# A change to a kernel

A Trainium2 kernel in raw Bass. Each change is traced through the code before it is run; then its result is given, and at the end why.

## The inputs

From the reference program:

~~~python
kernel_name = 'mk_conv_attn_hybrid_d2_conv_nhwc128_8b78d5'
~~~

The reference program's inputs, by name, type and shape:

~~~text
x: float32 [4, 32, 128, 128]
L0_conv_key_w: float32 [1, 16, 16, 9, 2]
L0_conv_key_skip_w: float32 [1, 16]
L0_conv_key_skip_b: float32 [16]
L0_conv_query_w: float32 [1, 16, 16, 9, 2]
L0_conv_query_skip_w: float32 [1, 16]
L0_conv_query_skip_b: float32 [16]
L0_conv_value_w: float32 [1, 16, 16, 9, 2]
L0_conv_value_skip_w: float32 [1, 16]
L0_conv_value_skip_b: float32 [16]
L0_conv_proj_w: float32 [16, 1, 32, 17, 2]
L0_conv_proj_skip_w: float32 [16, 1]
L0_conv_proj_skip_b: float32 [1]
L0_conv_norm1_g: float32 [1]
L0_conv_norm1_b: float32 [1]
L0_conv_attn_norm_g: float32 [1]
L0_conv_attn_norm_b: float32 [1]
L0_conv_norm2_g: float32 [1]
L0_conv_norm2_b: float32 [1]
L0_conv_mixer_w1: float32 [1, 1, 32, 17, 2]
L0_conv_mixer_skip_w1: float32 [1, 1]
L0_conv_mixer_skip_b1: float32 [1]
L0_conv_mixer_norm_g1: float32 [1]
L0_conv_mixer_norm_b1: float32 [1]
L0_conv_mixer_w2: float32 [1, 1, 32, 17, 2]
L0_conv_mixer_skip_w2: float32 [1, 1]
L0_conv_mixer_skip_b2: float32 [1]
L0_conv_mixer_norm_g2: float32 [1]
L0_conv_mixer_norm_b2: float32 [1]
L0_conv_mixer_out_g: float32 [1]
L0_conv_mixer_out_b: float32 [1]
L1_attn_rotation_params: float32 [16384]
L1_attn_entangle_params: float32 [16384]
L1_attn_Wq: float32 [128, 128]
L1_attn_Wk: float32 [128, 128]
L1_attn_Wv: float32 [128, 128]
L1_ffn_router_w: float32 [128, 8]
L1_ffn_router_b: float32 [8]
L1_ffn_expert_w: float32 [8, 128, 128]
L1_ffn_expert_b: float32 [8, 128]
~~~

## The kernel

This version passes the check below. Parts that the changes do not touch are left out, as marked.

~~~python
from contextlib import ExitStack
import numpy as np
import concourse.bass as bass
from concourse import mybir
F32 = mybir.dt.float32
F32R = mybir.dt.float32r
F16 = mybir.dt.float16
ALU = mybir.AluOpType
ACT = mybir.ActivationFunctionType
AX = mybir.AxisListType
P = 128
NB, NT, NH, NW = 4, 32, 128, 128
# ... lines 13 to 55 left out
    low = np.zeros((ROWS, K17))
# ... lines 57 to 59 left out
    low[0, 0] = 1
# ... lines 61 to 103 left out
        self.before, self.per = self.n, per
# ... lines 105 to 119 left out
def memory(nc, ctx, where):
# ... lines 121 to 149 left out
        m.rows, m.cols, m.batch, m.low, m.var = tab('rows', FM), tab('cols', FM), tab('batch'), tab('low'), tab('var')
# ... lines 151 to 276 left out
    with ExitStack() as l2:
        m.lnH = sb(l2, "normed_high", [P, RING, GRP, P], F16)
        m.lnL = sb(l2, "normed_low", [P, RING, GRP, P], F16)
        m.ln = sb(l2, "normed", [P, 4, GRP, D])
# ... lines 281 to 291 left out
def stage_tokens(nc, held, m, ins, const):
    s = semaphores(nc, held, "tokens", "dft tables x0 x1 x2 x3 weights cleared scalars v sums averaged added rooted split "
                                       "first copied spread picked fixed high low second evicted wready wturned wcopied")
# ... lines 295 to 312 left out
    with nc.Block() as block:
# ... lines 314 to 341 left out
        def _(act):
# ... lines 343 to 386 left out
            for lo, hi in chunks:
# ... lines 388 to 391 left out
                e.then_inc(s.high, 1)
# ... lines 393 to 447 left out
        def _(vec):
# ... lines 449 to 488 left out
            def low(i):
                lo, hi = chunks[i]
                vec.wait_ge(s.high, i + 1)
                for b in range(NB):
                    t = slice(NT * b, NT * b + NT)
                    e = vec.scalar_tensor_tensor(out=m.h33L[:, t, lo:hi], in0=m.half33[:, t, lo:hi], scalar=m.col[:, 16 + b:17 + b],
                                                 in1=m.h33H[:, t, lo:hi], op0=ALU.mult, op1=ALU.subtract)
                e.then_inc(s.low, 1)
# ... lines 497 to 551 left out
def stage_modes(nc, held, m):
    s = semaphores(nc, held, "modes", "v modes weights high turned copied gram upper lower spread")
# ... lines 554 to 558 left out
    with nc.Block() as block:
        @block.vector
        def _(vec):
# ... lines 562 to 583 left out
            vec.drain().then_inc(s.high, 1)
# ... lines 585 to 664 left out
        def _(pe):
            pe.wait_ge(s.high, 1)
# ... lines 667 to 942 left out
def stage_inverse(nc, held, m, kind, mix=None, ins=None):
    s = semaphores(nc, held, "inverse_" + kind, "in0 in1 in2 in3 v sized rooted total scaled turned high low first bhigh "
# ... lines 945 to 1002 left out
    with nc.Block() as block:
# ... lines 1004 to 1042 left out
        def _(pe):
            def first(q):
                if q == 0:
                    pe.wait_ge(s.high, len(COEF_BANKS))
# ... lines 1047 to 1079 left out
            for r, xs in enumerate(COEF_BANKS):
                if r >= 6:
                    pe.wait_ge(s.high, r - 5)
# ... lines 1083 to 1099 left out
        def _(act):
# ... lines 1101 to 1126 left out
            for r, xs in enumerate(COEF_BANKS):
                act.wait_ge(s.turned, r + 1)
                n = len(xs)
                act.activation(m.coefH[:, :, xs[0]:xs[0] + n], turned(r), ACT.Copy, scale=up[0:FM] if kind == 'proj' else 1.0).then_inc(s.high, 1)
# ... lines 1131 to 1155 left out
        def _(vec):
# ... lines 1157 to 1219 left out
            for r, xs in enumerate(COEF_BANKS):
                vec.wait_ge(s.high, r + 1)
                n = len(xs)
                dst, high = (t[:, :, xs[0]:xs[0] + n] for t in (m.coefL, m.coefH))
                vec.scalar_tensor_tensor(out=dst, in0=turned(r), scalar=up[0:FM] if kind == 'proj' else 1.0, in1=high,
# ... lines 1225 to 1570 left out
def turn_at(n, low):
    return {2: 2 + 2 * low, 3: 10 + low, 4: 21 + low}.get(n, (n - 4) * KT + 14 + 2 * low)
def norm_at(n, i):
    return {1: i // 2 - 1, 2: 6 + i, 3: 14 + i, 4: 24 + i}.get(n, (n - 4) * KT + 18 + 2 * i)
def norms_at(n):
    return {1: 1, 2: 12, 3: 20, 4: 30}.get(n, (n - 4) * KT + 28)
# ... lines 1577 to 1595 left out
def stage_attention(nc, held, m, ins, f):
    s = semaphores(nc, held, "attn", "scored inner outer high low valued left_a left_b split prepared pool_v turned "
# ... lines 1598 to 1617 left out
    with nc.Block() as block:
        @block.tensor
        def _(pe):
# ... lines 1621 to 1636 left out
            def values(t):
                c, k = divmod(t, KT)
                par = c // QN % 2
                pe.wait_ge(s.high, t + 1)
# ... lines 1641 to 1705 left out
            def turn_next(t):
                pe.wait_ge(f.normed, t + 1)
# ... lines 1708 to 1770 left out
        def _(act):
# ... lines 1772 to 1783 left out
            def normed_next(t):
# ... lines 1785 to 1788 left out
                e.then_inc(f.normed, 1)
            def high_next(t):
                act.wait_ge(f.turned, t + 1)
                act.copy(m.lnH[:, t], banked(m, t % 2)).then_inc(f.high, 1)
# ... lines 1793 to 1832 left out
        def _(vec):
# ... lines 1834 to 1936 left out
            def low_next(t):
                vec.wait_ge(f.high, t + 1)
# ... lines 1939 to 1958 left out
            for t in range(STEPS):
# ... lines 1960 to 1963 left out
                vec.tensor_copy(m.wH[:, t % DEEP, :], m.wt[:, t % 2, :]).then_inc(s.high, 1)
                if k == LEAD - 2 and c:
                    leave(c - 1)
                vec.wait_ge(s.high, t + 1)
# ... lines 1968 to 2031 left out
            for _ in row_variance(vec, chain, m, LAST, f.factor):
                pass
            steps = gate_algebra(vec, chain, m, f, 0, [0])
            next(steps)
            vec.wait_ge(f.rooted, 2)
            row_shift(vec, chain, m, LAST, f.factor)
            for _ in steps:
                pass
        @block.gpsimd
        def _(pool):
            done = 0
            def after(e):
                nonlocal done
                done += 1
                e.then_inc(s.pool_v, 1)
                pool.wait_ge(s.pool_v, done)
            def prepare(n, i):
                if n >= 2 * QN and i == 0:
                    pool.wait_ge(s.valued, KT * QN * (n // QN - 1))
                par, g = n // QN % 2, i // 4
                img, tile = n * PERQ + 4 * g, n % QN * PERQ + 4 * g
                cols = slice(0, D - 1)
                x, t = m.b[:, img:img + 4, cols], m.centred[:, g, :, cols]
                high, low = m.vH[:, par, tile:tile + 4, cols], m.vL[:, par, tile:tile + 4, cols]
                if i % 4 == 0:
                    after(pool.tensor_tensor(t, x, over(m.fk[:, 0, img:img + 4], 2, D - 1), ALU.subtract))
                elif i % 4 == 1:
                    after(pool.tensor_tensor(t, t, over(m.fk[:, 1, img:img + 4], 2, D - 1), ALU.mult))
                elif i % 4 == 2:
                    after(pool.tensor_copy(high, t))
                else:
                    pool.tensor_tensor(low, t, high, ALU.subtract).then_inc(s.prepared, 1)
                    pool.wait_ge(s.prepared, 2 * n + g if n else 1)
            def split(c, i):
                h, part = i // 2, slice(i // 2 * 512, i // 2 * 512 + 512)
                if i == 0 and c:
                    _, filled, _, u = side(('result', c - 1, 2))
                    pool.wait_ge(filled, u + 1)
                if i % 2 == 0:
                    pool.wait_ge((s.left_a, s.left_b)[h], c + 1)
                    after(pool.tensor_copy(m.oH[:, part], m.oS[:, part]))
                else:
                    pool.tensor_tensor(m.oL[:, part], m.oS[:, part], m.oH[:, part], ALU.subtract).then_inc(s.split, 1)
            for i in range(4):
                prepare(0, i)
            pool.wait_ge(s.prepared_v, 1)
            for n in range(1, QN + 1):
                for i in range(8):
                    prepare(n, i)
            pool.memset(m.bias, 0.0).then_inc(f.cleared, 1)
            for c in range(1, CHUNKS):
                for k in range(KT):
                    if c == CHUNKS - 1 and k == 4:
                        pool.wait_ge(s.low, c * KT + k + 1)
                        pool.memset(m.ln[:, :, :, D - 1:D], 1.0).then_inc(f.ones, 1)
                    if k < 4:
                        pool.wait_ge(s.low, c * KT + k + 1)
                        split(c - 1, k)
                    if c + QN < CHUNKS and 4 <= k < 12:
                        pool.wait_ge(s.low, c * KT + k + 1)
                        prepare(c + QN, k - 4)
            for i in range(4):
                split(CHUNKS - 1, i)
        @block.sync
        def _(sp):
            for c in range(CHUNKS):
                sp.wait_ge(s.norms, 2 * c + 2)
                if c >= 2:
                    sp.wait_ge(s.scored, KT * (c - 1))
                for src, dst in ((m.rowH, m.qH), (m.rowL, m.qL)):
                    sp.dma_start(dst[D - 1:D, c % 2, :].rearrange("p (i t) -> p i t", i=PERQ), src[:, c % 4, :])\
                        .then_inc(row[c % 2], 16)
                if c == 2:
                    with nc.allow_non_contiguous_dma(reason="weights of the experts, once"):
                        sp.dma_start(m.w8[:, 0:EC].rearrange("p (e c) -> p e c", e=EXPERTS),
                                     ins['L1_ffn_expert_w'].rearrange("e d c -> d e c")).then_inc(f.loaded, 16)
                        sp.dma_start(m.w8[:, EC:], ins['L1_ffn_router_w']).then_inc(f.loaded, 16)
                        sp.wait_ge(f.cleared, 1)
                        sp.dma_start(m.bias[D - 1:D, 0:EC].rearrange("p (e c) -> p e c", e=EXPERTS),
                                     ins['L1_ffn_expert_b'].unsqueeze(0)).then_inc(f.biased, 16)
                        sp.dma_start(m.bias[D - 1:D, EC:], ins['L1_ffn_router_b'].unsqueeze(0)).then_inc(f.biased, 16)
BATCHES = [3, 5, 8, 8, 8]
RING = 16
DELAY = 5
def batch_plan():
    first = [sum(BATCHES[:k]) for k in range(len(BATCHES))]
    prep, pieces, exps = {}, {}, {}
    for k in range(1, len(BATCHES)):
        at, slots = first[k - 1] * GRP, BATCHES[k - 1] * GRP
        parts = min(7, slots // 5)
        spread = slots - 1 - parts - DELAY - 1
        for i in range(BATCHES[k]):
            prep.setdefault(at + i * spread // BATCHES[k], []).append(first[k] + i)
        for i in range(parts):
            pieces[at + slots - 1 - parts + i] = (k, parts)
        exps[at + slots - parts] = k
    return first, prep, pieces, exps
def gate_algebra(vec, c, m, s, k, first):
    n = BATCHES[k] * GRP
    up, down = m.wsize[:, 4:5], m.wsize[:, 5:6]
    logit, ex, cnt, win = (x[:, 0:n, :] for x in (m.logit, m.ex, m.cnt, m.win))
    gate, top, total = m.gate[:, first[k] * GRP:first[k] * GRP + n, :], m.g1[:, 0, 0:n], m.g1[:, 1, 0:n]
    vec.wait_ge(s.logits, first[k] + BATCHES[k])
    wide = m.ps[6 if k else 2][:, 0:n * 2 * EXPERTS].rearrange("p (t c e) -> p t c e", c=2, e=EXPERTS)
    c.step(vec.tensor_scalar(logit, wide[:, :, 0], down, None, ALU.mult))
    vec.scalar_tensor_tensor(out=logit, in0=wide[:, :, 1], scalar=down, in1=logit, op0=ALU.mult, op1=ALU.add)\
        .then_inc(s.copied, 1)
    vec.wait_ge(s.copied, k + 1)
    c.step(vec.tensor_reduce(top, logit, AX.X, ALU.max))
    vec.tensor_tensor(ex, logit, over(top, 2, EXPERTS), ALU.subtract).then_inc(s.shifted, 1)
    c.step(vec.tensor_copy(cnt, over(m.rank, 1, n)))
    for d in range(1, EXPERTS):
        ahead, later = slice(0, EXPERTS - d), slice(d, EXPERTS)
        c.step(vec.tensor_tensor(win[:, :, ahead], logit[:, :, ahead], logit[:, :, later], ALU.is_ge))
        c.step(vec.tensor_tensor(cnt[:, :, ahead], cnt[:, :, ahead], win[:, :, ahead], ALU.subtract))
        c.step(vec.tensor_tensor(cnt[:, :, later], cnt[:, :, later], win[:, :, ahead], ALU.add))
        yield
    vec.wait_ge(s.exp, k + 1)
    c.step(vec.scalar_tensor_tensor(out=gate, in0=cnt, scalar=1.5, in1=ex, op0=ALU.is_lt, op1=ALU.mult))
    c.step(vec.tensor_reduce(total, gate, AX.X, ALU.add))
    c.step(vec.tensor_scalar(total, total, up, None, ALU.mult))
    c.step(vec.reciprocal(total, total))
    vec.tensor_tensor(gate, gate, over(total, 2, EXPERTS), ALU.mult).then_inc(s.gates, 1)
    yield
def ffn_semaphores(nc, held):
    return semaphores(nc, held, "ffn", "loaded cleared biased v factor rooted weights ones normed turned high low logits "
                      "shifted exp copied gates squared floored tile_d tile_a chain scaled halved paired result "
                      "stored0 stored1")
def stage_ffn(nc, held, m, out, s):
    out_img = out.rearrange("b t h w -> h (b t) w")
    stored = [s.stored0, s.stored1]
    first, prep, pieces, exps = batch_plan()
    batch_of = [k for k, n in enumerate(BATCHES) for _ in range(n)]
    DBANK, ABANK = [2, 3, 7], [4, 5]
    order = []
    for n in range(NI + 1):
        order += [(n, 0), (n - 1, 2), (n, 1), (n - 1, 3)]
    order = [(n, e) for n, e in order if 0 <= n < NI]
    place = {key: i for i, key in enumerate(order)}
    with nc.Block() as block:
        @block.sync
        def _(sp):
            for g in range(NG):
                sp.wait_ge(s.result, (g + 1) * GRP)
                sp.dma_start(out_img[:, g * GRP:g * GRP + GRP, :], m.y[:, g % 2]).then_inc(stored[g % 2], 16)
            for u in (0, 1):
                sp.wait_ge(stored[u], NG // 2 * 16)
        @block.tensor
        def _(pe):
            def turn(t):
                pe.wait_ge(s.normed, t + 1)
                reached(pe, s.low, t - 1)
                for j in range(GRP):
                    mm = pe.transpose(m.ps[t % 2][:, j * P:j * P + P], m.ln[:, t % 4, j, :], m.ident)
                mm.then_inc(s.turned, 1)
            def logit(t):
                k = batch_of[t]
                pe.wait_ge(s.low, t + 1)
                if t == first[k]:
                    reached(pe, s.copied, k)
                for j in range(GRP):
                    at = ((t - first[k]) * GRP + j) * 2 * EXPERTS
                    part, cols = m.ps[6][:, at:at + 2 * EXPERTS], slice(EXPERTS * D, EXPERTS * D + 2 * EXPERTS)
                    pe.matmul(part, m.lnH[:, t % RING, j, :], m.w8H[:, cols], start=True, stop=False)
                    mm = pe.matmul(part[:, 0:EXPERTS], m.lnL[:, t % RING, j, :], m.w8H[:, cols][:, 0:EXPERTS],
                                   start=False, stop=True)
                mm.then_inc(s.logits, 1)
            def expert(n):
                t, j = divmod(n, GRP)
                pe.wait_ge(s.low, t + 1)
                for h, bank in ((0, m.ps[DBANK[n % 3]]), (1, m.ps[ABANK[n % 2]])):
                    if h == 0 and n >= 3:
                        pe.wait_ge(s.chain, place[n - 3, 3] + 1)
                    if h == 1 and n >= 2:
                        pe.wait_ge(s.scaled, n - 1)
                    cols = slice(512 * h, 512 * h + 512)
                    pe.matmul(bank, m.lnH[:, t % RING, j, :], m.w8H[:, cols], start=True, stop=False)
                    pe.matmul(bank, m.lnH[:, t % RING, j, :], m.w8L[:, cols], start=False, stop=False)
                    pe.matmul(bank, m.lnL[:, t % RING, j, :], m.w8H[:, cols], start=False, stop=True)\
                        .then_inc((s.tile_d, s.tile_a)[h], 1)
            for n in range(NI):
                expert(n)
                for t in prep.get(n - DELAY, []):
                    logit(t)
                for t in prep.get(n - 2, []):
                    turn(t)
        @block.scalar
        def _(act):
            def normed(t, tiles):
                reached(act, s.turned, t - 3)
                for j in tiles:
                    img = t * GRP + j
                    e = act.activation(m.ln[:, t % 4, j, 0:D - 1], m.b[:, img, 0:D - 1], ACT.Identity,
                                       scale=m.fac[:, 1, img:img + 1], bias=m.fac[:, 2, img:img + 1])
                if tiles[-1] == GRP - 1:
                    e.then_inc(s.normed, 1)
            def high(t):
                act.wait_ge(s.turned, t + 1)
                if t >= RING:
                    act.wait_ge(s.tile_a, (t - RING + 1) * GRP)
                act.copy(m.lnH[:, t % RING], banked(m, t % 2)).then_inc(s.high, 1)
            def exps_of(k):
                act.wait_ge(s.shifted, k + 1)
                part = m.ex[:, 0:BATCHES[k] * GRP, :]
                act.activation(part, part, ACT.Exp).then_inc(s.exp, 1)
            def scaled(n):
                act.wait_ge(s.tile_a, n + 1)
                act.wait_ge(s.gates, batch_of[n // GRP] + 1)
                if n >= 3:
                    act.wait_ge(s.halved, n - 2)
                for e in range(4):
                    o = act.activation(m.pb[:, n % 3, e, :], m.ps[ABANK[n % 2]][:, e * D:e * D + D], ACT.Copy,
                                       scale=m.gate[:, n, 4 + e:5 + e])
                o.then_inc(s.scaled, 1)
            for n in range(NI):
# ... lines 2247 to 2256 stand in the diff
        def _(vec):
            c = Chain(vec, s.v)
            def low(t):
                vec.wait_ge(s.high, t + 1)
                vec.tensor_tensor(m.lnL[:, t % RING], banked(m, t % 2), m.lnH[:, t % RING], ALU.subtract).then_inc(s.low, 1)
            def add(n, e):
                if not 0 <= n < NI:
                    return
                if e == 0:
                    vec.wait_ge(s.tile_d, n + 1)
                    vec.wait_ge(s.gates, batch_of[n // GRP] + 1)
                    if n >= 4:
                        vec.wait_ge(s.result, n - 3)
                    acc = m.b[:, n, :]
                else:
                    vec.wait_ge(s.chain, place[n, e - 1] + 1)
                    acc = m.u[:, n % 4, :]
                vec.scalar_tensor_tensor(out=m.u[:, n % 4, :], in0=m.ps[DBANK[n % 3]][:, e * D:e * D + D],
                                         scalar=m.gate[:, n, e:e + 1], in1=acc, op0=ALU.mult, op1=ALU.add)\
                    .then_inc(s.chain, 1)
            work = None
            for n in range(NI + 1):
                if n in pieces:
                    k, parts = pieces[n]
                    work = work or gate_algebra(vec, c, m, s, k, first)
                    for _ in range(-(-8 // parts)):
                        next(work, None)
                    if n + 1 not in pieces:
                        for _ in work:
                            pass
# ... lines 2287 to 2296 stand in the diff
                if n < NI:
                    pool.wait_ge(s.scaled, n + 1)
                    if n >= 2:
                        pool.wait_ge(s.paired, n - 1)
                    pool.tensor_tensor(m.half[:, n % 2], m.pb[:, n % 3, 0:2], m.pb[:, n % 3, 2:4], ALU.add).then_inc(s.halved, 1)
                if 0 <= n - 1 < NI:
                    v = n - 1
                    pool.wait_ge(s.halved, v + 1)
                    if v >= 2:
                        pool.wait_ge(s.result, v - 1)
                    pool.tensor_tensor(m.one[:, v % 2], m.half[:, v % 2, 0], m.half[:, v % 2, 1], ALU.add).then_inc(s.paired, 1)
                if 0 <= n - 2 < NI:
                    v = n - 2
                    g, j = divmod(v, GRP)
                    pool.wait_ge(s.paired, v + 1)
                    pool.wait_ge(s.chain, place[v, 3] + 1)
                    if j == 0 and g >= 2:
                        pool.wait_ge(stored[g % 2], g // 2 * 16)
                    pool.tensor_tensor(m.y[:, g % 2, j, :], m.one[:, v % 2], m.u[:, v % 4, :], ALU.add).then_inc(s.result, 1)
def build(nc, ins, const, where, out, upto=99):
    with ExitStack() as ctx:
        mix = nc.dram_tensor("mixed_scratch", (NI, NH, NW), F32, kind="Internal").ap()
        m = memory(nc, ctx, where)
        held, ffn = [], []
        stages = [
            lambda: stage_tokens(nc, held, m, ins, const),
            lambda: stage_modes(nc, held, m),
            lambda: stage_scores(nc, held, m),
            lambda: stage_mix(nc, held, m, mix),
            lambda: stage_inverse(nc, held, m, 'proj', mix=mix, ins=ins),
            lambda: stage_factors(nc, held, m),
            lambda: stage_inverse(nc, held, m, 'mix1', ins=ins),
            lambda: stage_mixer(nc, held, m),
            lambda: stage_inverse(nc, held, m, 'mix2'),
            lambda: stage_maps(nc, held, m, ins),
            lambda: stage_attention(nc, held, m, ins, ffn[0]),
            lambda: stage_ffn(nc, held, m, out, ffn[0]),
        ]
        for i, stage in enumerate(stages[:upto]):
            if i == 6:
                nc.clear_and_free_semaphores(held)
                held.clear()
                nc.all_engine_barrier()
                ffn.append(ffn_semaphores(nc, held))
            stage()
NAMES = ['x'] + SCALARS + [
    'L0_conv_key_w', 'L0_conv_key_skip_w', 'L0_conv_key_skip_b', 'L0_conv_query_w', 'L0_conv_query_skip_w',
    'L0_conv_query_skip_b', 'L0_conv_value_w', 'L0_conv_value_skip_w', 'L0_conv_value_skip_b', 'L0_conv_proj_w',
    'L0_conv_proj_skip_w', 'L0_conv_mixer_w1', 'L0_conv_mixer_w2', 'L1_attn_rotation_params',
    'L1_attn_entangle_params', 'L1_attn_Wq', 'L1_attn_Wk', 'L1_attn_Wv', 'L1_ffn_router_w', 'L1_ffn_router_b',
    'L1_ffn_expert_w', 'L1_ffn_expert_b']
def kernel(**inputs):
    import concourse.bacc as bacc
    from concourse.bass_utils import run_bass_kernel_spmd
    nc = bacc.Bacc("TRN2", target_bir_lowering=False, num_devices=1)
    arrays, ins = {}, {}
    for name in NAMES:
        a = np.ascontiguousarray(inputs[name])
        arrays[f"in_{name}"] = a
        ins[name] = nc.dram_tensor(f"in_{name}", a.shape, mybir.dt.from_np(a.dtype), kind="ExternalInput").ap()
    table, where = tables()
    arrays["tables"] = table
    const = nc.dram_tensor("tables", table.shape, F32, kind="ExternalInput").ap()
    out = nc.dram_tensor("result", inputs['x'].shape, F32, kind="ExternalOutput").ap()
    build(nc, ins, const, where, out)
    got = run_bass_kernel_spmd(nc, [arrays], core_ids=[0])
    return got.results[0]["result"]
~~~

## The check

Each version is built for the chip and then run in the instruction-level simulator with its race detector on. The run must end, and the outputs must be finite and agree with the reference within bounds. A version can fail by a data race, a semaphore race, a deadlock, NaN or inf, wrong values, a read of memory that it has not written, or a refusal by the build. The simulator fills memory that was never written with NaN and refuses most reads of bytes that still belong to an earlier tile.

## Change 1, to the kernel above

~~~diff
--- before.py
+++ after.py
@@ -2247,10 +2247,10 @@
                 scaled(n)
                 for t in prep.get(n - 1, []):
                     normed(t, (2, 3))
+                for t in prep.get(n, []):
+                    normed(t, (0, 1))
                 for t in prep.get(n - 2, []):
                     high(t)
-                for t in prep.get(n, []):
-                    normed(t, (0, 1))
                 if n in exps:
                     exps_of(exps[n])
         @block.vector
@@ -2287,10 +2287,10 @@
                         work = None
                 add(n, 0)
                 add(n - 1, 2)
+                for t in prep.get(n - 4, []):
+                    low(t)
                 add(n, 1)
                 add(n - 1, 3)
-                for t in prep.get(n - 3, []):
-                    low(t)
         @block.gpsimd
         def _(pool):
             for n in range(NI + 2):
~~~

### Trace

1. Hunk 1 (scalar queue, `stage_ffn`): within a trip, `normed(t, (0, 1))` for `prep.get(n)` now stands before `high(t)` for `prep.get(n - 2)`. It touches `m.ln` slots t % 4, `m.lnH` slots t % RING, PSUM banks t % 2, and semaphores `normed`, `turned`, `high` and, from group RING on, `tile_a`.
 Hunk 2 (vector queue): `low(t)` moves from `prep.get(n - 3)` at the end of the trip to `prep.get(n - 4)`, between `add(n - 1, 2)` and `add(n, 1)`. It touches `m.lnL`, banks t % 2, and semaphores `high`, `low`, `chain`.

2. The preparation slots come first. `BATCHES = [3, 5, 8, 8, 8]` sums to 32 groups; `normed` ends a group at `GRP - 1` with tiles (2, 3), so GRP = 4 and there are 128 images. `first` is [0, 3, 8, 16, 24].
 For k = 1: at = 0, slots = 12, parts = min(7, 2) = 2, spread = 12 - 1 - 2 - 5 - 1 = 3. The slots `i * 3 // 5` are 0, 0, 1, 1, 2. So prep[0] = [3, 4], prep[1] = [5, 6], prep[2] = [7].
 For k = 2: at = 12, slots = 20, parts = 4, spread = 9; `i * 9 // 8` gives 0 to 7, one group per trip from trip 12. For k = 3 and 4: slots = 32, parts = 6, spread = 19, about one group every two trips.

3. Hunk 1: can an earlier `normed` block a `high` that it needs? `normed` does `reached(act, s.turned, t - 3)`. The body of `reached` is left out; its uses fit a wait for that value when positive.
 Trip 0 handles groups 3 and 4 and needs turned 0 and 1. Trip 1 finishes them, then starts 5 and 6, needing turned 2 and 3, which are the turns of groups 0 to 2 from the preceding stage.
 Trip 2 finishes 5 and 6, then `normed(7, (0, 1))` needs turned 4, thus `turn(3)`. The tensor queue issues `turn(3)` in its trip 2, needing `s.normed` 4 (raised in scalar trip 1) and low 2. The `high(3)` that follows needs that same turned 4. No `high` is needed for it, so no cycle arises here.

4. Hunk 1, a middle trip: at trip 15, `normed(11, (0, 1))` needs turned 8, thus `turn(7)`, issued in tensor trip 4. The overwritten slot 11 % 4 = 3 was read by `turn(7)`, so that wait also orders its reuse.

5. Hunk 2, readers of the results: `logit(t)` runs in tensor trip p + 5 and waits `pe.wait_ge(s.low, t + 1)`. The new `low(t)` runs in vector trip p + 4, whose `add(n, 0)` needs tile_d p + 5, from `expert(p + 4)`. That expert precedes `logit` on the tensor queue, so this reader alone makes no cycle.

6. Hunk 2, the other waiter: `turn(t)` does `reached(pe, s.low, t - 1)`, guarding bank t % 2 against `low(t - 2)`. Does the later `low` still come before the turn that waits on it?
 Tensor trip 3 issues `expert(3)`, then the turns of prep[1]: `turn(5)` and `turn(6)`. `turn(5)` needs normed 6 and low 4. The groups of batch 0 (0, 1, 2) supply three increments; that code is left out, but `low(t)` counted as t + 1 throughout fixes the number. The fourth is `low(3)`.
 `low(3)` has p = 0, so it now stands in vector trip 4. Before the change it closed vector trip 3.

7. What stands in front of `low(3)` on the vector queue? `add(4, 0)` begins with `vec.wait_ge(s.tile_d, n + 1)`, that is tile_d >= 5. The increments come from `expert(0)`, `expert(1)` and so on, one each, so the fifth is `expert(4)`. The tensor queue issues `expert(4)` in trip 4, after `turn(5)` of trip 3.
 Thus `turn(5)` waits for `low(3)`, `low(3)` is behind `add(4, 0)`, which waits for `expert(4)`, which is behind `turn(5)`. Each queue runs its waits in program order; the Trainium skill's overview gives each engine its own instruction stream, synchronised only through semaphores. Nothing else increments `low` or `tile_d` in this stage.

8. Was the old placement free of this? Vector trip 3 needed tile_d 4 from `expert(3)`, issued ahead of `turn(5)`, and for `low(3)` and `low(4)` high 4 and 5, which rest on `turn(3)` and `turn(4)` of tensor trip 2; the remaining adds wait on the vector's own chain. So the old order closed, and the extra trip is what breaks it.

9. Later batches: `turn(t)` in trip p + 2 needs `low(t - 2)` in vector trip p' + 4, so p - p' must be at least 2. For k = 2 it is 2, and for k = 3 and 4 more. Only the dense k = 1 batch fails, but it is reached first.

10. Weighing: the scalar reorder closes by `turned`. The vector delay makes a certain cycle at tensor trip 3 and vector trip 4, on every schedule and before any later data access of this stage could matter. The forecast is a deadlock.

Verdict before the run: it deadlocks (chance of passing: 3 in 100).

### Result

The version deadlocked.

~~~text
DeadlockException: Deadlock detected!
simulate(): machine quiescent with 15 timeline(s) still parked — deadlock:
  Core 0: PE waits for DVE, DVE waits for PE.
  Core 0: PE is stuck at I-23154 (Matmult, kernel.py:2185): ffn_low (Sem111) is 3 and must be >= 4. DVE I-25885 (TensorTensor, kernel.py:2261) would add 1, but comes 3 instructions after I-25880, where DVE is stuck; 28 more instructions would add to it.
  Core 0: DVE is stuck at I-25880 (EventSemaphore, just before kernel.py:2274): ffn_tile_d (Sem119) is 4 and must be >= 5. PE I-23168 (Matmult, kernel.py:2210) would add 1, but comes 12 instructions after I-23154, where PE is stuck; 123 more instructions would add to it.
  Core 0: PL is stuck at I-27454 (EventSemaphore, just before kernel.py:2301): ffn_scaled (Sem122) is 4 and must be >= 5. ACT I-24764 (Activation, kernel.py:2243) would add 1, but comes 
~~~

## Trying a fix

Step 7 found it: PE in `turn(5)` has ffn_low 3 of 4; DVE in `add(4, 0)` has ffn_tile_d 4 of 5. With `low` one trip later, `turn` must follow `expert(4)`; delaying it likewise keeps both hunks. The message is cut at ACT.

~~~diff
--- before.py
+++ after.py
@@ -2214,5 +2214,5 @@
                 for t in prep.get(n - DELAY, []):
                     logit(t)
-                for t in prep.get(n - 2, []):
+                for t in prep.get(n - 3, []):
                     turn(t)
         @block.scalar
~~~

`turn(5)` now follows `expert(4)`, so `add(4, 0)` passes and `low(3)` can run. The new risk is `high(t)` in scalar trip p + 2 waiting for a turn in tensor trip p + 3. `expert(p + 3)` needs only `scaled(p + 1)`, and vector trip p + 3 needs results resting on that same scaling, so no cycle appears. `logit` still follows `low`. Slots and banks keep their semaphore guards, so a pass is likely. Chance of passing: 91 in 100.

The patched version passed the check.

The run confirms that turning one trip later breaks the cycle; it was not run on a chip. Both hunks stay and no wait is dropped, so it cures the fault. Against change 1 it gives up one trip of `turn`'s lead before `low` and `logit`; `low` again stands one trip after `turn`, as before the change. `prep.get(n - 3, [])` at the new `low` place is an untried alternative. The forecast's "needs only `scaled(p + 1)`" is false: `expert` also waits on `s.low` and `s.chain`. No hunk ran alone.

## Why change 1 failed

The code's own waits decide the case: an increment cannot arrive while its instruction stands behind a wait that needs work queued behind the waiter. Before the change, `low(3)` closed a vector trip whose experts all preceded `turn(5)`.

A chip would hang too, though not run. The Trainium skill's TensorE page lets only LDWEIGHTS be pulled ahead while matmuls stay in program order.

The trace in hindsight. The forecast was right, by the cause reported. Step 7 decided it, built on step 6. Step 6 calls `turn` "the other waiter", but `expert(n)` also waits on `s.low`, for group n // GRP. Group 3 is first needed there in tensor trip 12, and `low(3)` stands in vector trip 4, so that waiter does not change the verdict.

Step 3, and so the thresholds in steps 4 and 6, read `reached` without its body; the message's `must be >= 4` settles that reading for `turn(5)`. Step 6 inferred three `low` increments from left-out code, and the printed value 3 settles it.

Step 9's claim that batch 2 would close recounts correctly: its groups stand one per trip, so p - p' is 2. It was not run with `turn` at its old trip: the patched version turns in trip p + 3, where a difference of 1 is enough, as in the dense batch. Step 3's finding that the scalar reorder makes no cycle was not run alone; the patched version passed with the reorder in place and later turns.

To carry over. When work that raises a semaphore is moved later in an in-order queue, list every waiter on that semaphore and check, over the whole schedule and first where it is densest, that the waits now in front of it do not need, directly or through other queues, work queued behind one of those waiters.
